# Tail of the last chunk in the Mamba block: output projection, row statistics and transposed-row copy spread over PE, DVE and ACT

A Trainium2 kernel in raw Bass, reviewed for correctness before it was run.

## The reference

~~~python
import numpy as np
import jax
import jax.numpy as jnp
def _softmax(x, axis=-1):
    return jax.nn.softmax(x, axis=axis)
def _gelu(x):
    return jax.nn.gelu(x, approximate=True)
def _silu(x):
    return jax.nn.silu(x)
def _sigmoid(x):
    return jax.nn.sigmoid(x)
def _layernorm(x, axis=-1, eps=1e-05):
    m = jnp.mean(x, axis=axis, keepdims=True)
    v = jnp.var(x, axis=axis, keepdims=True)
    return (x - m) / jnp.sqrt(v + eps)
def _scatter_add(tgt, idx, src, axis=0):
    return tgt.at[idx].add(src)
def _segment_sum(src, seg, n):
    return jax.ops.segment_sum(src, seg, n)
kernel_name = 'mk_seq_preln_d1_jaxref_r4_1d669d'
def setup_inputs(seed: int=0):
    np.random.seed(seed)
    _w = jnp.asarray
    def _L0_attn_setup():
        import jax, jax.numpy as jnp
        import numpy as np
        from jax import lax
        D_STATE = 16
        DT_RANK = 64
        def _layernorm(x, g, b, eps=1e-05):
            mu = jnp.mean(x, axis=-1, keepdims=True)
            var = jnp.var(x, axis=-1, keepdims=True)
            return (x - mu) * lax.rsqrt(var + eps) * g + b
        def _causal_depthwise_conv(x, w, b):
            B, L, C = x.shape
            K = w.shape[-1]
            xc = jnp.transpose(x, (0, 2, 1))
            y = lax.conv_general_dilated(xc, w, window_strides=(1,), padding=[(K - 1, 0)], dimension_numbers=('NCH', 'OIH', 'NCH'), feature_group_count=C)
            return jnp.transpose(y + b[None, :, None], (0, 2, 1))
        def _selective_scan(u, delta, A, Bm, Cm, D):
            Bsz, L, Di = u.shape
            N = A.shape[-1]
            xs = (jnp.transpose(delta, (1, 0, 2)), jnp.transpose(Bm, (1, 0, 2)), jnp.transpose(Cm, (1, 0, 2)), jnp.transpose(u, (1, 0, 2)))
            def step(s, inp):
                d_t, B_t, C_t, u_t = inp
                dA = jnp.exp(d_t[..., None] * A)
                dBu = d_t[..., None] * B_t[:, None, :] * u_t[..., None]
                s = dA * s + dBu
                y_t = jnp.einsum('bdn,bn->bd', s, C_t)
                return (s, y_t)
            s0 = jnp.zeros((Bsz, Di, N), dtype=u.dtype)
            _, ys = lax.scan(step, s0, xs)
            y = jnp.transpose(ys, (1, 0, 2))
            return y + u * D
        def _mamba(h, W_in, conv_w, conv_b, W_xproj, W_dt, b_dt, A_log, D_param, W_out):
            xz = h @ W_in
            x_in, z = jnp.split(xz, 2, axis=-1)
            x_c = jax.nn.silu(_causal_depthwise_conv(x_in, conv_w, conv_b))
            dbc = x_c @ W_xproj
            dt, Bm, Cm = jnp.split(dbc, [DT_RANK, DT_RANK + D_STATE], axis=-1)
            delta = jax.nn.softplus(dt @ W_dt + b_dt)
            A = -jnp.exp(A_log)
            y = _selective_scan(x_c, delta, A, Bm, Cm, D_param)
            y = y * jax.nn.silu(z)
            return y @ W_out
        key = jax.random.key(seed)
        ks = jax.random.split(key, 10)
        B, L, d = (2, 256, 256)
        Di = 2 * d
        inp = {}
        inp['x'] = jax.random.normal(ks[0], (B, L, d), jnp.float32)
        inp['ln_g'] = jnp.ones((d,), jnp.float32)
        inp['ln_b'] = jnp.zeros((d,), jnp.float32)
        inp['W_in'] = jax.random.normal(ks[1], (d, 2 * Di), jnp.float32) / np.sqrt(d)
        inp['conv_w'] = jax.random.normal(ks[2], (Di, 1, 4), jnp.float32) * 0.5
        inp['conv_b'] = jnp.zeros((Di,), jnp.float32)
        inp['W_xproj'] = jax.random.normal(ks[3], (Di, DT_RANK + 2 * D_STATE), jnp.float32) / np.sqrt(Di)
        inp['W_dt'] = jax.random.normal(ks[4], (DT_RANK, Di), jnp.float32) / np.sqrt(DT_RANK)
        inp['b_dt'] = jax.random.normal(ks[5], (Di,), jnp.float32) * 0.1
        inp['A_log'] = jnp.log(jnp.broadcast_to(jnp.arange(1, D_STATE + 1, dtype=jnp.float32), (Di, D_STATE)))
        inp['D_param'] = jnp.ones((Di,), jnp.float32)
        inp['W_out'] = jax.random.normal(ks[6], (Di, d), jnp.float32) / np.sqrt(Di)
        return inp
    _L0_attn_in = _L0_attn_setup()
    def _L0_ffn_setup():
        import jax, jax.numpy as jnp
        import numpy as np
        D_MODEL = 256
        N_EXPERTS = 8
        TOP_K = 2
        LN_EPS = 1e-05
        key = jax.random.key(seed)
        ks = jax.random.split(key, 8)
        B, S, d, E = (2, 512, D_MODEL, N_EXPERTS)
        f = 2 * d
        s_in = 0.02
        return {'x': jax.random.normal(ks[0], (B, S, d), jnp.float32), 'Wg': jax.random.normal(ks[1], (d, E), jnp.float32) * s_in, 'bg': jnp.zeros((E,), jnp.float32), 'W1': jax.random.normal(ks[2], (E, d, f), jnp.float32) * s_in, 'b1': jnp.zeros((E, f), jnp.float32), 'W2': jax.random.normal(ks[3], (E, f, d), jnp.float32) * s_in, 'b2': jnp.zeros((E, d), jnp.float32), 'gamma': jnp.ones((d,), jnp.float32), 'beta': jnp.zeros((d,), jnp.float32)}
    _L0_ffn_in = _L0_ffn_setup()
    _d = {'L0_attn_x': _L0_attn_in['x'], 'L0_attn_ln_g': _L0_attn_in['ln_g'], 'L0_attn_ln_b': _L0_attn_in['ln_b'], 'L0_attn_W_in': _L0_attn_in['W_in'], 'L0_attn_conv_w': _L0_attn_in['conv_w'], 'L0_attn_conv_b': _L0_attn_in['conv_b'], 'L0_attn_W_xproj': _L0_attn_in['W_xproj'], 'L0_attn_W_dt': _L0_attn_in['W_dt'], 'L0_attn_b_dt': _L0_attn_in['b_dt'], 'L0_attn_A_log': _L0_attn_in['A_log'], 'L0_attn_D_param': _L0_attn_in['D_param'], 'L0_attn_W_out': _L0_attn_in['W_out'], 'L0_ffn_Wg': _L0_ffn_in['Wg'], 'L0_ffn_bg': _L0_ffn_in['bg'], 'L0_ffn_W1': _L0_ffn_in['W1'], 'L0_ffn_b1': _L0_ffn_in['b1'], 'L0_ffn_W2': _L0_ffn_in['W2'], 'L0_ffn_b2': _L0_ffn_in['b2'], 'L0_ffn_gamma': _L0_ffn_in['gamma'], 'L0_ffn_beta': _L0_ffn_in['beta']}
    _x0 = _d['L0_attn_x']
    _d['L0_attn_x'] = jax.random.normal(jax.random.fold_in(jax.random.key(seed), 1), (8, 1024, 256), dtype=_x0.dtype)
    del _x0
    return _d
def reference(L0_attn_x, L0_attn_ln_g, L0_attn_ln_b, L0_attn_W_in, L0_attn_conv_w, L0_attn_conv_b, L0_attn_W_xproj, L0_attn_W_dt, L0_attn_b_dt, L0_attn_A_log, L0_attn_D_param, L0_attn_W_out, L0_ffn_Wg, L0_ffn_bg, L0_ffn_W1, L0_ffn_b1, L0_ffn_W2, L0_ffn_b2, L0_ffn_gamma, L0_ffn_beta):
    def _L0_attn_ref(x, ln_g, ln_b, W_in, conv_w, conv_b, W_xproj, W_dt, b_dt, A_log, D_param, W_out):
        import jax, jax.numpy as jnp
        import numpy as np
        from jax import lax
        D_STATE = 16
        DT_RANK = 64
        def _layernorm(x, g, b, eps=1e-05):
            mu = jnp.mean(x, axis=-1, keepdims=True)
            var = jnp.var(x, axis=-1, keepdims=True)
            return (x - mu) * lax.rsqrt(var + eps) * g + b
        def _causal_depthwise_conv(x, w, b):
            B, L, C = x.shape
            K = w.shape[-1]
            xc = jnp.transpose(x, (0, 2, 1))
            y = lax.conv_general_dilated(xc, w, window_strides=(1,), padding=[(K - 1, 0)], dimension_numbers=('NCH', 'OIH', 'NCH'), feature_group_count=C)
            return jnp.transpose(y + b[None, :, None], (0, 2, 1))
        def _selective_scan(u, delta, A, Bm, Cm, D):
            Bsz, L, Di = u.shape
            N = A.shape[-1]
            xs = (jnp.transpose(delta, (1, 0, 2)), jnp.transpose(Bm, (1, 0, 2)), jnp.transpose(Cm, (1, 0, 2)), jnp.transpose(u, (1, 0, 2)))
            def step(s, inp):
                d_t, B_t, C_t, u_t = inp
                dA = jnp.exp(d_t[..., None] * A)
                dBu = d_t[..., None] * B_t[:, None, :] * u_t[..., None]
                s = dA * s + dBu
                y_t = jnp.einsum('bdn,bn->bd', s, C_t)
                return (s, y_t)
            s0 = jnp.zeros((Bsz, Di, N), dtype=u.dtype)
            _, ys = lax.scan(step, s0, xs)
            y = jnp.transpose(ys, (1, 0, 2))
            return y + u * D
        def _mamba(h, W_in, conv_w, conv_b, W_xproj, W_dt, b_dt, A_log, D_param, W_out):
            xz = h @ W_in
            x_in, z = jnp.split(xz, 2, axis=-1)
            x_c = jax.nn.silu(_causal_depthwise_conv(x_in, conv_w, conv_b))
            dbc = x_c @ W_xproj
            dt, Bm, Cm = jnp.split(dbc, [DT_RANK, DT_RANK + D_STATE], axis=-1)
            delta = jax.nn.softplus(dt @ W_dt + b_dt)
            A = -jnp.exp(A_log)
            y = _selective_scan(x_c, delta, A, Bm, Cm, D_param)
            y = y * jax.nn.silu(z)
            return y @ W_out
        h = _layernorm(x, ln_g, ln_b)
        return x + _mamba(h, W_in, conv_w, conv_b, W_xproj, W_dt, b_dt, A_log, D_param, W_out)
    def _L0_ffn_ref(x, Wg, bg, W1, b1, W2, b2, gamma, beta):
        import jax, jax.numpy as jnp
        import numpy as np
        D_MODEL = 256
        N_EXPERTS = 8
        TOP_K = 2
        LN_EPS = 1e-05
        logits = jnp.einsum('bsd,de->bse', x, Wg) + bg
        topk_vals, topk_idx = jax.lax.top_k(logits, TOP_K)
        topk_w = jax.nn.softmax(topk_vals, axis=-1)
        h = jax.nn.relu(jnp.einsum('bsd,edf->bsef', x, W1) + b1)
        eo = jnp.einsum('bsef,efd->bsed', h, W2) + b2
        sel = jnp.take_along_axis(eo, topk_idx[..., None], axis=2)
        mixed = jnp.sum(sel * topk_w[..., None], axis=2)
        y = mixed + x
        mu = jnp.mean(y, axis=-1, keepdims=True)
        var = jnp.mean(jnp.square(y - mu), axis=-1, keepdims=True)
        return gamma * (y - mu) * jax.lax.rsqrt(var + LN_EPS) + beta
    x = L0_attn_x
    x = x + _L0_attn_ref(_layernorm(x, axis=-1), L0_attn_ln_g, L0_attn_ln_b, L0_attn_W_in, L0_attn_conv_w, L0_attn_conv_b, L0_attn_W_xproj, L0_attn_W_dt, L0_attn_b_dt, L0_attn_A_log, L0_attn_D_param, L0_attn_W_out)
    x = x + _L0_ffn_ref(_layernorm(x, axis=-1), L0_ffn_Wg, L0_ffn_bg, L0_ffn_W1, L0_ffn_b1, L0_ffn_W2, L0_ffn_b2, L0_ffn_gamma, L0_ffn_beta)
    return x
_drawn_inputs = setup_inputs
def setup_inputs(seed=0):
    import zlib
    import numpy as np
    out = dict(_drawn_inputs(seed))
    spreads = {'L0_attn_ln_g': (1.0, 0.2),
     'L0_attn_ln_b': (0.0, 0.1),
     'L0_attn_conv_b': (0.0, 0.1),
     'L0_attn_D_param': (1.0, 0.2),
     'L0_ffn_bg': (0.0, 0.515),
     'L0_ffn_b1': (0.0, 0.8),
     'L0_ffn_b2': (0.0, 0.346),
     'L0_ffn_gamma': (1.0, 0.2),
     'L0_ffn_beta': (0.0, 0.1)}
    factors = {'L0_attn_b_dt': 3.025, 'L0_ffn_W1': 2.89}
    for name, (base, spread) in spreads.items():
        noise = np.random.default_rng([zlib.crc32(name.encode()), seed]).standard_normal(out[name].shape)
        drawn = base * np.exp(spread * noise) if base else spread * noise
        out[name] = jnp.asarray(drawn.astype(out[name].dtype))
    for name, factor in factors.items():
        out[name] = (out[name] * factor).astype(out[name].dtype)
    return out
~~~

## The kernel before

This version passed the check below.

Parts that the change does not touch are left out, as marked.

~~~python
from contextlib import ExitStack
import concourse.bass as bass
from concourse import mybir
P = 128
CH = 512
NT = CH // P
EPS = 1e-5
ALU = mybir.AluOpType
ACT = mybir.ActivationFunctionType
AX = mybir.AxisListType
F32 = mybir.dt.float32
I32 = mybir.dt.int32
U32 = mybir.dt.uint32
W1_RING = 4
W1_EARLY = 1
def wait(eng, sem, per, c, k):
    if isinstance(c, int):
        if per * c + k > 0:
            eng.wait_ge(sem, per * c + k)
    else:
        eng.wait_ge(sem, c * per + k)
def wait_apart(eng, passed, waits):
# ... lines 23 to 26 left out
def mamba_moe_kernel(nc, x, ln_g, ln_b, W_in, conv_w, conv_b, W_xproj, W_dt, b_dt, A_log, D_param, W_out,
                     Wg, bg, W1, b1, W2, b2, gamma, beta, out):
    B, L, D = x.shape
    DI = W_in.shape[1] // 2
    G = DI // P
    KD = D // P
    N = A_log.shape[1]
    R = W_dt.shape[0]
    TAPS = conv_w.shape[2]
    HALO = TAPS - 1
    NC = B * L // CH
    assert L == 2 * CH and NC % 2 == 0 and NT == 4 and G == 4 and KD == 2 and R + 2 * N == 96
    E = Wg.shape[1]
    T = NC * NT
    xf = x.rearrange("b l d -> (b l) d")
    x_t = xf.rearrange("(c i p) d -> c p i d", p=P, i=NT)
    x1_dram = nc.dram_tensor("x1_scratch", (B * L, D), F32, kind="Internal").ap()
    x1_t = x1_dram.rearrange("(c i p) d -> c p i d", p=P, i=NT)
    b_dram = nc.dram_tensor("b_scratch", (2, 2 * N, CH), F32, kind="Internal").ap()
    xs_dram = nc.dram_tensor("xs_scratch", (E * xs_region(T) + (E - 1) * P, D + 2), F32, kind="Internal").ap()
    F = W1.shape[2]
    KF = F // P
    with ExitStack() as ctx:
        NTT = 2 * T + E - 1
        ident = ctx.enter_context(nc.sbuf_tensor("ident", [P, P], F32))
        turned_h = ctx.enter_context(nc.sbuf_tensor("turned_h", [P, KD * CH], F32))
# ... lines 53 to 55 left out
        acc_dram = nc.dram_tensor("acc_scratch", ((T + 4) * P, D), F32, kind="Internal").ap()
        order_done = ctx.enter_context(nc.semaphore("order_step"))
        tabs = ctx.enter_context(nc.semaphore("table_step"))
        aside_done = ctx.enter_context(nc.semaphore("aside_done"))
        scat = ctx.enter_context(nc.semaphore("rows_scattered"))
        rows_c = ctx.enter_context(nc.sbuf_tensor("rows_c", [P, N * CH], F32))
        w_in = ctx.enter_context(nc.semaphore("experts_loaded"))
# ... lines 63 to 69 left out
        b_rows = ctx.enter_context(nc.sbuf_tensor("b_rows", [P, (N - 4) * CH], F32))
        delta = ctx.enter_context(nc.sbuf_tensor("delta", [P, G * CH], F32))
        drive_u = ctx.enter_context(nc.sbuf_tensor("drive_u", [P, 2 * CH], F32))
# ... lines 73 to 77 left out
        b1_in = ctx.enter_context(nc.semaphore("b1_loaded"))
        small_in = ctx.enter_context(nc.semaphore("rows_loaded"))
        w1_in = [ctx.enter_context(nc.semaphore(f"w1_loaded{i}")) for i in range(W1_RING)]
# ... lines 81 to 92 left out
def mamba_block(nc, x_t, x1_t, b_dram, ln_g, ln_b, W_in, conv_w, conv_b, W_xproj, W_dt, b_dt, A_log, D_param,
# ... lines 94 to 96 left out
    K_DT = 97
    SG = N * G
    LAST = NC * G - 1
    NA = 5
    NBU = 4
    NWD = 3
    BMS = (2, 5)
    NTP = len(BMS)
    HB = N // 2
    NB = HB - NTP
    E = Wg.shape[1]
    T = NC * NT
    REG = xs_region(T)
    XW = D + 2
    NTT = 2 * T + E - 1
    PADS = E + NTT - 2 * T
    NOWHERE = 1e9
    acc_t = acc_dram[0:T * P, :].rearrange("(c i p) d -> c p i d", p=P, i=NT)
    DIRECT = (1, 4, 7, 10, 13)
    ND = len(DIRECT)
    STAGED = (0, 6, 12)
    cc = rows_c[:].rearrange("p (n t) -> p n t", n=N)
    with ExitStack() as ctx:
        def sb(name, shape, dt=F32):
            return ctx.enter_context(nc.sbuf_tensor(name, shape, dt))
        def sem(name):
            return ctx.enter_context(nc.semaphore(name))
# ... lines 124 to 194 left out
        ps_a = ctx.enter_context(nc.psum_tensor("ps_a", [P, NA, CH], F32))
        ps_y = ctx.enter_context(nc.psum_tensor("ps_y", [P, NT, P], F32))
        ps_p = ctx.enter_context(nc.psum_tensor("ps_p", [P, 2, CH], F32))
# ... lines 198 to 233 left out
        wd_turned = sem("turned_dve")
        wp_turned = sem("turned_pool")
        carry_act = sem("carry_act")
        carry_pool = sem("carry_pool")
        gated = sem("gated")
        x1_out = sem("x1_stored")
        made = sem("masks_made")
        lnr_step = sem("routed_ln_step")
        xn_done = sem("xn_done")
        meta = sem("row_meta_done")
        route = sem("route_step")
        e_done = sem("e_done")
        pad_done = sem("padding_made")
        pad_out = sem("pads_stored")
        counts_made = sem("tail_counts_made")
        NW = 8
        FIRST = [("h", 0), ("h", 1), ("x", 0), ("x", 1), ("x", 2), ("x", 3), ("conv", 3), ("dbc", 0), ("bturn", 0), ("dt", 0),
                 ("dt", 1), ("turnu", 0)]
        START = [("z", 0, 0, 0, 1, 1), ("z", 1, 0, 0, 1, 2), ("z", 2, 0, 1, 1, 3), ("z", 3, 0, 2, 1, 4),
                 ("h", 0, 1, 4, 1, 2), ("h", 1, 1, 5, 1, 2), ("x", 0, 1, 8, 1, 2), ("x", 1, 1, 10, 1, 2),
                 ("turnu", 1, 0, 13, 1, 2)]
        START_DIAGONALS = (2, 3)
        END = [("back", 2, 0, 54, 1, 2)]
        XL_LAST = NC * SG - 14
        OUT_EARLY = NC * SG - 5
        SPIN_FIRST = {"dbc": 8, "bturn": 3, "turnu": 12}
        SPIN_LAST = {"out": 4, "turnx": 14, "logit": 4, "rank": 4}
        STEADY = [("h", 0, 1, 0, 1, 3), ("h", 1, 1, 1, 1, 5), ("back", 3, -1, 6, 1, 3), ("x", 0, 1, 7, 2, 3),
                  ("dt", 2, 0, 8, 1, 2), ("out", 0, -1, 11, 2, 3), ("turnu", 1, 0, 12, 1, 4), ("x", 1, 1, 14, 1, 6),
                  ("out", 1, -1, 16, 2, 6), ("x", 2, 1, 21, 1, 3), ("conv", 0, 1, 22, 1, 2), ("x", 3, 1, 23, 2, 2),
                  ("conv", 1, 1, 23, 4, 6), ("dt", 3, 0, 27, 1, 3), ("conv", 2, 1, 27, 3, 5),
                  ("turnu", 2, 0, 34, 1, 2), ("conv", 3, 1, 32, 4, 7), ("turnx", 0, -1, 37, 1, 4),
                  ("turnx", 1, -1, 37, 1, 4), ("logit", 0, -1, 40, 1, 4), ("dbc", 0, 1, 41, 1, 3),
                  ("bturn", 0, 1, 42, 1, 4), ("back", 1, 0, 42, 1, 4), ("rank", 0, -1, 44, 1, 0),
                  ("back", 0, 0, 45, 1, 2), ("turnu", 3, 0, 46, 1, 2), ("dt", 0, 1, 48, 1, 0), ("dt", 1, 1, 49, 1, 3),
                  ("z", 0, 1, 54, 1, 1), ("z", 1, 1, 57, 1, 2), ("z", 2, 1, 58, 2, 6), ("turnu", 0, 1, 60, 1, 2),
                  ("back", 2, 0, 62, 1, 4), ("z", 3, 1, 61, 2, 5)]
        HALO_AT = 0
        XL_AT = 11
        SILU_U = 41
        SILU_Z = 73
        NORM = (54, 58)
        ADD_DT = ((49, 0), (51, 1), (74, 2), (95, 3))
        RESIDUAL = ((10, 0), (4, 1))
        STATS = (47, 48)
        INV_STD = (51, 54, 55)
        FACTOR = 28
        STATS_X1 = (26, 27)
        INV_STD_X1 = (28, 28)
        FACTOR_X1 = 17
        XN = (34, 38)
        ROUTE = (38, 39, 40, 40, 40, 41, 41, 41, 41, 41, 45, 45, 45, 45)
        EXP_W = (44, 46, 46)
        IDS_0 = 46
        IDS_1 = 58
        SCATTER = ((25, 0, 0), (25, 0, 1), (27, 0, 2), (28, 0, 3), (32, 1, 0), (33, 1, 1), (35, 1, 2), (38, 1, 3))
        DIAGONALS = (54, 57, 61, 63)
        DRIVE = (4, 4, 10, 10)
        KEEP_EARLY = (4, 9)
        GATE = 3
        TURN_D = {9: 0, 11: 1, 14: 2, 15: 3, 19: 4}
        TURN_P = {9: 0, 15: 1, 20: 2}
        SKIP_Y = 7
        WEIGH_P = {5: 0, 8: 1, 10: 2}
        DU_AT = 5
        STEPS = (NC + 2) * SG
        def due(at, offset, d, span=SG):
            c, rest = divmod(at - offset, span)
            return c + d if rest == 0 and 0 <= c + d < NC else None
# ... lines 303 to 315 left out
        place = {(kind, g, q): u for u, (kind, g, q, _, _, _) in enumerate(table)}
        def full(kind, g, q):
            return place[kind, g, q] + 1
        def emptied(kind, g, q):
            u = place[kind, g, q]
            return proj_free[u % 2], u // 2 + 1
        def proj(kind, g, q):
            if (kind, g, q) == ("back", G - 1, NC - 1):
                return ps_a[:, NA - 1, :]
# ... lines 325 to 368 left out
        def _(sync):
            def load_x(q):
                if q > 0:
                    sync.wait_ge(norm_done, q)
                if q >= 3:
                    sync.wait_ge(proj_full, full("logit", 0, q - 3))
                sync.dma_start(xb[:], x_t[q]).then_inc(x_in, 16)
            def load_again(q):
                if q + 2 < NC:
                    sync.wait_ge(proj_full, full("h", 1, q + 2))
                if q > 0:
                    sync.wait_ge(x1_out, 16 * q)
                    sync.wait_ge(xn_done, q)
                sync.dma_start(hx[:], x_t[q]).then_inc(xr_in, 16)
            def store_x1(q):
                for j in range(2):
                    sync.wait_ge(*emptied("out", j, q))
                sync.dma_start(x1_t[q], hx[:]).then_inc(x1_out, 16)
            def store_rows(q):
                sync.wait_ge(xn_done, q + 1)
# ... lines 389 to 391 left out
            def store_bc(q):
                sync.wait_ge(*emptied("dbc", 0, q))
                sync.dma_start(b_dram[q % 2], dbc[R:R + 2 * N, :]).then_inc(b_out, 16)
            def load_b(q, m):
# ... lines 396 to 423 left out
            ):
                with nc.allow_non_contiguous_dma(reason="small weights"):
                    sync.dma_start(dst, src).then_inc(w_in, 16)
            load_x(1)
            store_bc(0)
# ... lines 429 to 453 left out
            for h in range(2):
                sync.wait_ge(wd_done, ND * t + (3, 5)[h])
                sync.wait_ge(wp_done, 3 * t + (2, 3)[h])
                sync.dma_start(*experts[h]).then_inc(w_ready, 16)
            sync.wait_ge(exp_done, NC * SG)
            sync.wait_ge(du_done, NC * G)
            sync.wait_ge(dbu_done, products(t, HB - 1))
            sync.wait_ge(proj_full, full("turnu", G - 1, NC - 1))
            for dst, src, loaded in expert_rows:
                sync.dma_start(dst, src).then_inc(loaded, 16)
            sync.wait_ge(pad_done, 2)
            for j in range(E, PADS):
# ... lines 466 to 484 left out
        def _(dve):
# ... lines 486 to 501 left out
            def route_step(q, j):
# ... lines 503 to 508 left out
                if j == 0:
                    dve.wait_ge(proj_full, full("logit", 0, q))
                    ins = dve.tensor_reduce(mx[:], logits(q), AX.X, ALU.max)
                elif j == 1:
# ... lines 513 to 527 left out
                elif j == 10:
                    dve.wait_ge(proj_full, full("rank", 0, q))
                    ins = dve.tensor_tensor(pick[:], sel[:], ranks(q).unsqueeze(1).broadcast_to([P, 2, NT, E]),
                                            ALU.mult)
# ... lines 532 to 538 left out
            def first_conv(g):
                dve.wait_ge(*emptied("x", g, 0))
                dst = xslot(0, g)
                dve.tensor_scalar(dst, xin[:, g, 0:CH], cw[:, g, 0:1], cb[:, g:g + 1], ALU.mult, ALU.add
# ... lines 543 to 547 left out
            def add_dt(q, g):
                dve.wait_ge(sp_step[g], 3 * q + 3)
                dve.scalar_tensor_tensor(dl[:, g, :], proj("dt", g, q), 0.0, dl[:, g, :], ALU.max, ALU.add
                                         ).then_inc(emptied("dt", g, q)[0], 1)
            def scan(c, g, n):
                t = c * G + g
# ... lines 554 to 559 left out
                if held(n):
# ... lines 561 to 563 left out
                    dst = ss[:, s % 2, n // 3 % 2, :]
                else:
                    dst = ps_a[:, bank(k), :]
                init = 0.0
                if c % 2:
                    init = carry[:, g, n:n + 1]
                    if held(n):
                        dve.wait_ge(carry_pool, 3 * (G * (c // 2) + g) + n // 6 + 1)
                    else:
                        dve.wait_ge(carry_act, kept(k))
                pair = ps_a[:, bank(k), :], dbu[:, k // 2 % NBU, n % 2, :]
                decay, drive = reversed(pair) if n // 2 in BMS else pair
                dve.tensor_tensor_scan(dst, decay, drive, init, ALU.mult, ALU.add).then_inc(scan_done, 1)
            def weigh(t, j):
                n = DIRECT[j]
                k, s = t * N + n, ND * t + j
                dve.wait_ge(scan_done, k + 2)
                if s >= NWD:
                    dve.wait_ge(wd_turned, s - NWD + 1)
                if t % G == 0:
                    for m in {n // 2, (n + 1) // 2}:
                        dve.wait_ge(c_in[m], 16 * (t // G + 1))
                dve.tensor_tensor(wd[:, s % NWD], states(k, 2), cc[:, n:n + 2, :], ALU.mult
                                  ).then_inc(wd_done, 1)
            def gate(t):
                c, g = t // G, t % G
                dve.wait_ge(wd_turned, ND * t + ND)
                dve.wait_ge(wp_turned, 3 * t + 3)
                dve.wait_ge(silu_z, c + 1)
                z = zt[:, c % 2, :, g * P:(g + 1) * P]
                dve.tensor_tensor(z, ps_y[:], z, ALU.mult).then_inc(gated, 1)
            def last_stats():
                q = NC - 1
                dve.wait_ge(rs_done, 3 * q + 1)
                for j in range(2):
                    dve.wait_ge(*emptied("out", j, q))
                    for i in range(2 * j, 2 * j + 2):
                        dve.bn_stats(st[:, i, :], hx[:, i, :]).then_inc(last_step, 1)
                for i in range(NT):
                    dve.wait_ge(last_step, i + 1)
                    dve.bn_aggr(mv[:, i, :], st[:, i, :]).then_inc(last_step, 1)
            def last_rows():
                q = NC - 1
                dve.wait_ge(prm1, q + 1)
                dve.wait_ge(scat, 16 * 2 * NT * q)
                dve.wait_ge(acc_out, 16 * q)
                dve.wait_ge(proj_full, full("turnx", 1, q - 1))
                dve.wait_ge(*emptied("out", 1, q))
                for i in range(2, NT):
                    ins = dve.tensor_scalar(stage[:, i, 0:D], hx[:, i, :], x_ln[:, 0, i:i + 1], x_ln[:, 1, i:i + 1],
                                            ALU.mult, ALU.add)
                ins.then_inc(xn_dve, 1)
            dve.memset(eps[:, 0:1], EPS * EPS).then_inc(zeroed, 1)
            dve.memset(eps[:, 1:2], EPS).then_inc(zeroed, 1)
            stats_a(0)
            stats_b(0)
            dve.memset(ones[:], 1.0).then_inc(zeroed, 1)
            dve.memset(first[:], 1.0).then_inc(zeroed, 1)
            for e in range(E):
                dve.memset(base[:, e:e + 1], float(e * REG)).then_inc(zeroed, 1)
                dve.memset(seen[:, e:e + 1], float(e * REG)).then_inc(zeroed, 1)
            dve.wait_ge(zeroed, 8)
            dve.memset(first[:, :, 0], 0.0).then_inc(zeroed, 1)
            dve.wait_ge(w_conv, 16 * 3)
            dve.wait_ge(made, 1)
            for g in range(G):
                for k in range(TAPS):
                    dve.tensor_scalar(taps[:, g, k, :], ident[:], cw[:, g, k:k + 1], None, ALU.mult)
                ins = dve.tensor_scalar(skipd[:, g, :], ident[:], dp[:, g:g + 1], None, ALU.mult)
            ins.then_inc(const_done, 1)
            for g in range(G - 1):
                first_conv(g)
            stats_a(1)
            stats_b(1)
            dve.wait_ge(prm, 2)
            dve.wait_ge(proj_full, full("h", 1, 0))
            for i in range(NT):
                ins = dve.tensor_scalar(hx[:, i, :], xb[:, i, :], rr[:, 1, 0, i:i + 1], nb[:, 1, 0, i:i + 1],
                                        ALU.mult, ALU.add)
            ins.then_inc(norm_done, 1)
# ... lines 644 to 647 left out
            for at in range(STEPS):
                c, s = divmod(at, SG)
                t, n = divmod(at, N)
                if c < NC:
                    scan(c, s // N, n)
                if at == NC * SG:
                    dve.wait_ge(scan_done, NC * SG)
                    dve.memset(pad[:, 0:D + 1], 0.0).then_inc(pad_done, 1)
                    dve.memset(pad[:, D + 1:], NOWHERE).then_inc(pad_done, 1)
# ... lines 657 to 703 left out
        def _(pool):
# ... lines 705 to 728 left out
            def times_u(t):
# ... lines 730 to 732 left out
                if t >= 2:
                    pool.wait_ge(dbu_done, NB * (t - 1))
                    pool.wait_ge(proj_full, full("turnu", (t - 2) % G, (t - 2) // G))
                pool.wait_ge(*emptied("dt", g, q))
                pool.tensor_tensor(du[:, g % 2, :], dl[:, g, :], xslot(q, g), ALU.mult).then_inc(du_done, 1)
            def times_b(t, m):
# ... lines 739 to 767 left out
            for at in range(STEPS // 2):
# ... lines 769 to 775 left out
                if at == NC * G * HB + 3:
                    pool.wait_ge(scan_done, NC * SG)
                    pool.iota(jf, pattern=[[P, T]], base=0, channel_multiplier=0,
                              allow_small_or_imprecise_dtypes=True).then_inc(counts_made, 1)
# ... lines 780 to 798 left out
        def _(act):
            def set_halo(q):
                if q > 0:
                    act.wait_ge(proj_full, full("conv", 3, q - 1))
                if q == 1:
                    act.wait_ge(conv_step, TAPS * (G - 1))
                if q % 2 == 0:
                    act.memzero(xin[:, :, 0:HALO]).then_inc(halo, 1)
                else:
                    act.copy(xin[:, :, 0:HALO], xin[:, :, CH:CH + HALO]).then_inc(halo, 1)
            def inv_std(q, step):
                r = q % 3
# ... lines 811 to 825 left out
            def stats_x1(q, step):
                if q == NC - 1:
                    return
                if step == 0:
                    for j in range(2):
                        act.wait_ge(*emptied("out", j, q))
                    if q > 0:
                        act.wait_ge(prm1, q)
                    act.mul(nm[:, 1, :], sums[:], -1.0 / D).then_inc(lnr_step, 1)
                else:
                    act.wait_ge(lnr_step, 2 * q + 1)
                    if q > 0:
                        if q < NC - 1:
                            act.wait_ge(scat, 16 * 2 * NT * q)
                        act.wait_ge(acc_out, 16 * q)
                        act.wait_ge(proj_full, full("turnx", 1, q - 1))
                        act.wait_ge(proj_full, full("out", 1, q - 1))
                    junk = rows_from(q, 1)
                    for i in range(NT):
# ... lines 845 to 847 left out
            def inv_std_x1(q, step):
# ... lines 849 to 851 left out
                elif step == 0:
                    act.wait_ge(last_step, 2 * NT)
                    act.wait_ge(prm1, q)
                    act.mul(nm[:, 1, :], mv[:, :, 0], -1.0)
# ... lines 856 to 861 left out
            def normalise(q, tiles):
                r = q % 3
                act.wait_ge(prm, q + 1)
                if q > 0:
                    act.wait_ge(proj_full, full("h", 1, q - 1))
                if q > 2:
                    act.wait_ge(x1_out, 16 * (q - 2))
# ... lines 869 to 874 left out
            def normalise_x1(q, tiles):
                act.wait_ge(prm1, q + 1)
                if q > 0:
                    act.wait_ge(scat, 16 * 2 * NT * q)
                    act.wait_ge(acc_out, 16 * q)
                    act.wait_ge(proj_full, full("turnx", 1, q - 1))
                for i in tiles:
                    ins = act.activation(stage[:, i, 0:D], hx[:, i, :], ACT.Identity, bias=x_ln[:, 1, i:i + 1],
# ... lines 883 to 885 left out
            def row_meta(q, k):
# ... lines 887 to 893 left out
                else:
                    for i in range(NT):
                        act.mul(rows[:, i, D:D + 1], ex[:, i:i + 1], wt[:, i:i + 1])
                act.copy(rows[:, :, D + 1], idf[:, 0, q * NT:(q + 1) * NT]).then_inc(meta, 1)
            def weight_exp(q, step):
                if step == 0:
# ... lines 900 to 909 left out
            def residual_base(q):
# ... lines 911 to 913 left out
                for i in range(NT):
                    ins = act.activation(hx[:, i, :], hx[:, i, :], ACT.Identity, bias=nb[:, r, 1, i:i + 1],
                                         scale=sc[:, r, i:i + 1])
                ins.then_inc(xl_done, 1)
            def empty(kind, g, q):
                act.wait_ge(proj_full, full(kind, g, q))
                src, taken = proj(kind, g, q), emptied(kind, g, q)[0]
                if kind == "h":
                    act.activation(hT[:, g, :], src, ACT.Identity, bias=lnb[:, g:g + 1], scale=lng[:, g:g + 1]
                                   ).then_inc(taken, 1)
                elif kind == "x":
                    if g == 0:
                        act.wait_ge(halo, q + 1)
                    act.copy(xin[:, g, HALO:], src).then_inc(taken, 1)
                elif kind == "z":
                    if g == 0 and q >= 2:
                        act.wait_ge(proj_full, full("out", 1, q - 2))
                    act.copy(zt[:, q % 2, g, :], src).then_inc(taken, 1)
                elif kind == "conv":
                    t = q * G + g
                    if t >= 6:
                        act.wait_ge(gated, t - 6)
                        act.wait_ge(du_done, t - 5)
                    act.activation(xslot(q, g), src, ACT.Identity, bias=cb[:, g:g + 1]).then_inc(taken, 1)
                elif kind == "dbc":
                    act.wait_ge(b_out, 16 * q)
                    if q > 0:
                        act.wait_ge(proj_full, full("bturn", 0, q - 1))
                    act.copy(dbc[0:R + 2 * N, :], src[0:R + 2 * N, :]).then_inc(taken, 1)
                elif kind == "turnx":
                    if g == 0:
                        act.wait_ge(norm_done, min(q + 3, NC))
                        if q > 0:
                            act.wait_ge(proj_full, full("logit", 0, q - 1))
                    act.copy(rT[:, g, :], src).then_inc(taken, 1)
                    if (g, q) == (1, NC - 1):
                        for i in range(NT):
                            act.activation(stage_b[:, i, 0:D], hx[:, i, :], ACT.Identity, bias=x_ln[:, 1, i:i + 1],
                                           scale=x_ln[:, 0, i:i + 1])
                elif kind == "turnu":
                    act.wait_ge(tb_done, 2 * NTP * (q * G + g))
                    act.copy(duT[:].rearrange("p i d -> p (i d)"), src).then_inc(taken, 1)
                elif kind == "bturn":
                    act.wait_ge(dg_done, NTP * q)
                    rows = src[:, 0:NT * 2 * N].rearrange("p (i n) -> p i n", i=NT)
                    for p, b in enumerate(BMS):
                        ins = act.copy(bT[:, :, p, :], rows[:, :, 2 * b:2 * b + 2])
                    ins.then_inc(taken, 1)
                elif kind == "out" and q == NC - 1:
                    act.copy(hx[:, 2 * g:2 * g + 2, :], src.rearrange("p (i d) -> p i d", i=2)).then_inc(taken, 1)
                elif kind == "out":
                    for i in range(2 * g, 2 * g + 2):
                        ins = act.activation(hx[:, i, :], src[:, (i - 2 * g) * D:(i - 2 * g + 1) * D], ACT.Copy,
                                             accum_out=sums[:, i:i + 1])
                    ins.then_inc(taken, 1)
                else:
                    act.copy(zt[:, q % 2, :, g * P:(g + 1) * P], src.rearrange("p (i d) -> p i d", i=NT)
                             ).then_inc(taken, 1)
            def diagonals(q, j):
                p = j // 2
                act.wait_ge(*emptied("bturn", 0, q))
                if q > 0:
                    act.wait_ge(tb_done, 2 * (NTP * (G * q - 1) + p) + 2)
# ... lines 977 to 981 left out
            def soft_abs(q, g):
                act.wait_ge(proj_full, full("dt", g, q))
                if q > 0:
                    act.wait_ge(du_done, (q - 1) * G + g + 1)
                    act.wait_ge(exp_done, ((q - 1) * G + g + 1) * N)
                act.activation(dl[:, g, :], proj("dt", g, q), ACT.Abs).then_inc(sp_step[g], 1)
            def soft_exp(q, g):
                act.wait_ge(sp_step[g], 3 * q + 1)
# ... lines 990 to 993 left out
            def silu_u(q):
                for g in range(G):
                    act.wait_ge(*emptied("conv", g, q))
                for lo, hi in ((q * G % 6, min(q * G % 6 + G, 6)), (0, max(q * G % 6 + G - 6, 0))):
                    if hi > lo:
                        ins = act.activation(xc[:, lo:hi, :], xc[:, lo:hi, :], ACT.Silu)
                ins.then_inc(u_done, 1)
            def silu_gate(q):
                for i in range(NT):
                    act.wait_ge(*emptied("z", i, q))
                act.activation(zt[:, q % 2], zt[:, q % 2], ACT.Silu).then_inc(silu_z, 1)
            def exp_a(c, g, n):
                k = (c * G + g) * N + n
                if n == 0:
                    act.wait_ge(*emptied("dt", g, c))
                dst = ps_a[:, bank(k), :]
                j = before(k)
# ... lines 1011 to 1020 left out
            def keep(k):
                t, n = k // N, k % N
                act.wait_ge(*released(k))
                act.copy(carry[:, t % G, n:n + 2], states(k, 2)[:, :, CH - 1]).then_inc(carry_act, 1)
            def follows(k):
                return next(j for j in range(k + 1, k + N) if bank(j) == bank(k))
# ... lines 1027 to 1038 left out
            for dst, src in ((lng[:], ln_g.rearrange("(k p) -> p k", p=P)), (lnb[:], ln_b.rearrange("(k p) -> p k", p=P))):
                with nc.allow_non_contiguous_dma(reason="small weights"):
                    act.dma_start(dst, src).then_inc(w_first, 16)
            for dst, src in ((cw[:], conv_w.rearrange("(g p) o k -> p g (o k)", p=P)),
                             (dp[:], D_param.rearrange("(g p) -> p g", p=P)),
                             (cb[:], conv_b.rearrange("(g p) -> p g", p=P))):
                with nc.allow_non_contiguous_dma(reason="small weights"):
                    act.dma_start(dst, src).then_inc(w_conv, 16)
            act.preload_act_table_set("natural_log_exp_and_others")
            act.wait_ge(zeroed, 6)
# ... lines 1049 to 1061 left out
            for g in range(G):
# ... lines 1063 to 1066 left out
                else:
                    act.wait_ge(*emptied("conv", 3, 0))
                ins = act.activation(xslot(0, g), xslot(0, g), ACT.Silu)
            ins.then_inc(u_done, 1)
# ... lines 1071 to 1153 left out
        def _(pe):
# ... lines 1155 to 1157 left out
            def project(kind, g, q, part, parts):
# ... lines 1159 to 1169 left out
                elif kind == "x":
                    if g == 0 and part == 0:
                        pe.wait_ge(*emptied("h", 0, q))
                        pe.wait_ge(*emptied("h", 1, q))
                    for k in range(KD * part // parts, KD * (part + 1) // parts):
                        ins = pe.matmul(dst, win[:, k, g * P:(g + 1) * P], hT[:, k, :],
# ... lines 1176 to 1180 left out
                elif kind == "conv":
                    if part == 0:
                        pe.wait_ge(const_done, 1)
                        pe.wait_ge(*emptied("x", g, q))
                    for k in range(TAPS * part // parts, TAPS * (part + 1) // parts):
                        ins = pe.matmul(dst, taps[:, g, k, :], xin[:, g, k:k + CH],
# ... lines 1187 to 1193 left out
                elif kind == "dt":
                    if g == 0:
                        pe.wait_ge(*emptied("dbc", 0, q))
                    ins = pe.matmul(dst, wdt[:, g * P:(g + 1) * P], dbc[:], start=True, stop=True)
                elif kind == "turnx":
# ... lines 1199 to 1204 left out
                elif kind == "logit":
                    for k in range(KD):
                        pe.wait_ge(*emptied("turnx", k, q))
                    pe.matmul(dst[:, 0:NT * E], ones[0:1, :], bgb[:].unsqueeze(1).broadcast_to([1, NT, E]), start=True,
                              stop=False, skip_group_check=True)
# ... lines 1210 to 1232 left out
                elif kind == "bturn":
                    pe.wait_ge(*emptied("dbc", 0, q))
                    for i in range(NT):
                        ins = pe.transpose(dst[:, i * 2 * N:(i + 1) * 2 * N], dbc[R:R + 2 * N, i * P:(i + 1) * P],
# ... lines 1237 to 1241 left out
                else:
                    if part == 0 and g == 0:
                        pe.wait_ge(*emptied("back", 2, q))
                        pe.wait_ge(*emptied("back", 3, q))
                    if q == NC - 1:
                        if part == parts - 1:
# ... lines 1248 to 1256 left out
                if part == parts - 1:
                    ins.then_inc(proj_full, 1)
            def out_part(q, j, groups):
                for i in range(2):
                    dst = proj("out", j, q)[:, i * D:(i + 1) * D]
# ... lines 1262 to 1290 left out
            def drive(t, p, h):
                c, g = t // G, t % G
                k = t * N + 2 * BMS[p] + h
                if h == 0:
                    pe.wait_ge(*emptied("turnu", g, c))
                    pe.wait_ge(dg_done, NTP * c + p + 1)
                    for j in (before(k), before(k + 1)):
                        if j is not None:
                            pe.wait_ge(*released(j))
                            if j // SG % 2 == 0:
                                pe.wait_ge(carry_act, kept(j))
                for i in range(NT):
# ... lines 1303 to 1311 left out
                if t <= LAST:
                    for j in range(2 * NTP):
                        if n == DRIVE[j]:
                            drive(t, j // 2, j % 2)
                    if n == SKIP_Y:
                        begin_y(t)
                    if n in TURN_D:
                        turn_d(t, TURN_D[n])
                    if n in TURN_P:
                        turn_p(t, TURN_P[n])
            pe.wait_ge(made, 1)
            spin(30)
            pe.wait_ge(zeroed, 25)
            pe.wait_ge(made, 2)
            for kind, g in FIRST:
                if (kind, g) == ("x", 0):
                    pe.wait_ge(w_first, 16 * 3)
                if kind in SPIN_FIRST and g == 0:
                    spin(SPIN_FIRST[kind])
                if (kind, g) == ("dbc", 0):
                    pe.wait_ge(w_in, 16 * NW)
                project(kind, g, 0, 0, 1)
            for at in range(STEPS):
                turns(at // N, at % N)
                if at == OUT_EARLY:
                    pe.wait_ge(xl_done, NC)
                    for k in range(G - 1):
                        pe.wait_ge(*emptied("back", k, NC - 1))
                    for j in range(2):
                        out_part(NC - 1, j, range(G - 1))
                for kind, g, d, offset, parts, _, only in uses:
                    for part in range(parts):
                        q = due(at, offset + part, d)
                        if q is not None and there(kind, g, d, q - d, only):
                            project(kind, g, q, part, parts)
def rows_of(t, c):
    return t[c] if isinstance(c, int) else t[bass.ds(c, 1)].rearrange("c p i d -> (c p) i d")
def wait_slot(eng, sem, t, ring, slot, per=16, more=0):
    if isinstance(t, int):
        v = per * (t // ring + 1 + more)
        if v > 0:
            eng.wait_ge(sem, v)
    else:
        wait(eng, sem, per // ring, t, per * (1 + more) - per // ring * slot)
def moe_block(nc, x1_dram, out_t, xs_dram, ident, tabi, aside, tabs, aside_done, scat, order, order_done, acc_dram,
              w1, w1_t, w1_in, w2, w_in, b1r, b1_in, b2b, gm, bt, small_in, NC, D, KD, E, F):
    KF = F // P
    T = NC * NT
    XW = D + 2
    REG = xs_region(T)
    NTT = 2 * T + E - 1
    LAG = 2
    RING = W1_RING
    PEEL = LAG + 5 + (NTT - LAG - 5) % RING
    TURNS = (NTT - PEEL) // RING
    SLICE = NC * NT * D // TURNS
    CT = 2
    W = CT * D
    PIECES = NC * NT // CT
    SLOTS = 6
    LOADS = 16
    BATCHES = [(0, 1), (1, 1), *((c, 2) for c in range(2, PIECES - 2, 2)), (PIECES - 2, 1), (PIECES - 1, 1)]
    acc_t = acc_dram[0:T * P, :].rearrange("(c i p) d -> c p i d", i=NT, p=P)
    assert NC * NT * D == TURNS * SLICE and SLICE % D == 0
    with ExitStack() as ctx:
        def sb(name, shape, dt=F32):
            return ctx.enter_context(nc.sbuf_tensor(name, shape, dt))
        def sem(name):
            return ctx.enter_context(nc.semaphore(name))
# ... lines 1381 to 1397 left out
        ps_x = ctx.enter_context(nc.psum_tensor("e_ps_x", [P, 2, CH], F32))
        ps_h = ctx.enter_context(nc.psum_tensor("e_ps_h", [P, 2, KF, P], F32))
        ps_o = ctx.enter_context(nc.psum_tensor("e_ps_o", [P, 2, CH], F32))
        ps_b = ctx.enter_context(nc.psum_tensor("e_ps_b", [P, 2, CH], F32))
# ... lines 1402 to 1589 left out
        def _(act):
            act.preload_act_table_set("natural_log_exp_and_others")
            def tile_step(s, slot):
                par = slot % 2
                if real(s):
# ... lines 1595 to 1597 left out
                    wait(act, h_full, 1, s, -1)
                    act.copy(xT[:, par].rearrange("p k n -> p (k n)"), ps_x[:, par, 0:KD * P]).then_inc(x_copied, 1)
            def load_x1(i):
                act.wait_ge(x1_up, i + 1)
# ... lines 1602 to 1680 left out
_INS = ['L0_attn_x', 'L0_attn_ln_g', 'L0_attn_ln_b', 'L0_attn_W_in', 'L0_attn_conv_w', 'L0_attn_conv_b',
# ... lines 1682 to 1684 left out
_OUTS = [((8, 1024, 256), 'float32')]
def kernel(**inputs):
# ... lines 1687 to 1692 left out
    for name in _INS:
        a = _np.ascontiguousarray(inputs[name])
        arrays[f"in_{name}_dram"] = a
        args.append(nc.dram_tensor(f"in_{name}_dram", a.shape, _mybir.dt.from_np(a.dtype), kind="ExternalInput").ap())
    for i, (shape, dtype) in enumerate(_OUTS):
        dt = _mybir.dt.from_np(_np.dtype(dtype))
        args.append(nc.dram_tensor(f"out_{i}_dram", shape, dt, kind="ExternalOutput").ap())
# ... lines 1700 to 1704 left out
~~~

## The change

The change shortens the serial tail after the last scan. The two halves of the last output projection start at separate PE steps, so the first half no longer waits for the second's slot in the schedule. DVE takes the last layer-norm statistics straight from the projection's PSUM result instead of waiting for ACT's copy in `hx`. DVE also copies the second half of the last transposed rows, so ACT can go straight on to `stage_b`.

~~~diff
--- before.py
+++ after.py
@@ -254,9 +254,9 @@
                  ("turnu", 1, 0, 13, 1, 2)]
         START_DIAGONALS = (2, 3)
         END = [("back", 2, 0, 54, 1, 2)]
         XL_LAST = NC * SG - 14
-        OUT_EARLY = NC * SG - 5
+        OUT_EARLY = (NC * SG - 8, NC * SG - 5)
         SPIN_FIRST = {"dbc": 8, "bturn": 3, "turnu": 12}
         SPIN_LAST = {"out": 4, "turnx": 14, "logit": 4, "rank": 4}
         STEADY = [("h", 0, 1, 0, 1, 3), ("h", 1, 1, 1, 1, 5), ("back", 3, -1, 6, 1, 3), ("x", 0, 1, 7, 2, 3),
                   ("dt", 2, 0, 8, 1, 2), ("out", 0, -1, 11, 2, 3), ("turnu", 1, 0, 12, 1, 4), ("x", 1, 1, 14, 1, 6),
@@ -595,11 +595,11 @@
             def last_stats():
                 q = NC - 1
                 dve.wait_ge(rs_done, 3 * q + 1)
                 for j in range(2):
-                    dve.wait_ge(*emptied("out", j, q))
-                    for i in range(2 * j, 2 * j + 2):
-                        dve.bn_stats(st[:, i, :], hx[:, i, :]).then_inc(last_step, 1)
+                    dve.wait_ge(proj_full, full("out", j, q))
+                    for i in range(2):
+                        dve.bn_stats(st[:, 2 * j + i, :], proj("out", j, q)[:, i * D:(i + 1) * D]).then_inc(last_step, 1)
                 for i in range(NT):
                     dve.wait_ge(last_step, i + 1)
                     dve.bn_aggr(mv[:, i, :], st[:, i, :]).then_inc(last_step, 1)
             def last_rows():
@@ -612,8 +612,11 @@
                 for i in range(2, NT):
                     ins = dve.tensor_scalar(stage[:, i, 0:D], hx[:, i, :], x_ln[:, 0, i:i + 1], x_ln[:, 1, i:i + 1],
                                             ALU.mult, ALU.add)
                 ins.then_inc(xn_dve, 1)
+                dve.wait_ge(proj_full, full("logit", 0, q - 1))
+                dve.wait_ge(proj_full, full("turnx", 1, q))
+                dve.tensor_copy(rT[:, 1, :], proj("turnx", 1, q)).then_inc(emptied("turnx", 1, q)[0], 1)
             dve.memset(eps[:, 0:1], EPS * EPS).then_inc(zeroed, 1)
             dve.memset(eps[:, 1:2], EPS).then_inc(zeroed, 1)
             stats_a(0)
             stats_b(0)
@@ -944,10 +947,11 @@
                     if g == 0:
                         act.wait_ge(norm_done, min(q + 3, NC))
                         if q > 0:
                             act.wait_ge(proj_full, full("logit", 0, q - 1))
-                    act.copy(rT[:, g, :], src).then_inc(taken, 1)
-                    if (g, q) == (1, NC - 1):
+                    if (g, q) != (1, NC - 1):
+                        act.copy(rT[:, g, :], src).then_inc(taken, 1)
+                    else:
                         for i in range(NT):
                             act.activation(stage_b[:, i, 0:D], hx[:, i, :], ACT.Identity, bias=x_ln[:, 1, i:i + 1],
                                            scale=x_ln[:, 0, i:i + 1])
                 elif kind == "turnu":
@@ -1332,14 +1336,13 @@
                     pe.wait_ge(w_in, 16 * NW)
                 project(kind, g, 0, 0, 1)
             for at in range(STEPS):
                 turns(at // N, at % N)
-                if at == OUT_EARLY:
+                if at in OUT_EARLY:
                     pe.wait_ge(xl_done, NC)
                     for k in range(G - 1):
                         pe.wait_ge(*emptied("back", k, NC - 1))
-                    for j in range(2):
-                        out_part(NC - 1, j, range(G - 1))
+                    out_part(NC - 1, OUT_EARLY.index(at), range(G - 1))
                 for kind, g, d, offset, parts, _, only in uses:
                     for part in range(parts):
                         q = due(at, offset + part, d)
                         if q is not None and there(kind, g, d, q - d, only):
~~~

## The check

The check is the build for the chip, then a run in the instruction-level simulator with its race detector on. The run must end, and the outputs must be finite and agree with the reference within bounds. The ways it can end:

A. it passes
B. a data race: two accesses to the same memory (SBUF, PSUM or DRAM) that nothing orders, a PSUM bank conflict among them
C. a semaphore race: a wait that different increments can meet, or an increment or clear that is not ordered with a wait and can change what the wait sees
D. deadlock or hang: instructions wait on each other for ever, whether the build finds the cycle, the simulator stops, or the run times out
E. NaN or inf turns up in an output or on the way
F. wrong values: finite, but they differ from the reference by more than the check allows
G. a read of memory that was never written or still holds another tile's data, or an access out of bounds
H. the build refuses the kernel: no space, an operand or instruction that the hardware rules do not allow, or a check of the builder such as low-precision accumulation
I. the chip stops the program with an error

## The review, before the run

Constants: `SG` = 64, `N` = 16, `G` = 4, `NC` = 16. Hidden lines limit some checks.

**PSUM banks of `proj("out", j, NC-1)`: least trust.** The old `last_stats` waited for `emptied("out", j, q)`, which ACT raises when its copy is done. It then read `hx` in SBUF.

The new code waits for `proj_full, full("out", j, q)` instead and runs two `bn_stats` on `proj("out", j, q)[:, i*D:(i+1)*D]`. ACT's `empty("out", j, NC-1)` waits for the same count and runs `act.copy(hx[:, 2 * g:2 * g + 2, :], src...)` over the same 512 columns.

So one PE increment releases both engines onto the same 2 KiB bank and the same 128 partitions. No wait in either direction separates them, and this happens for j = 0 and j = 1. A 512-column ACT copy and two 256-column DVE reads each last several hundred ns, so they overlap in time as well.

The Trainium skill's page "PSUM — Partial Sum Buffer" says ScalarE and VectorE may not touch one bank and quadrant together, two reads included. The chip does not arbitrate and returns wrong data with a collision error. Elsewhere the visible code keeps the two apart: `add_dt` waits for ACT's `sp_step`, and `keep` waits for `released(k)` before ACT reads the states. Bytewise it is read against read, so the outcome depends on whether the detector counts bank conflicts between readers.

**Reuse of those banks by PE: safe.** ACT alone raises `emptied("out", ...)`, so that semaphore no longer covers DVE's reads. The next writers are `turnx` 0 and 1. They need `stage`, which needs `prm1`, and `inv_std_x1` waits for `last_step, 2 * NT` = 8. DVE makes exactly 4 + 4 increments, so the reads finish before the transposes.

**Early output halves: slots.** The last uses run `back` 0, `turnu` 3, `back` 2, `back` 3, `out` 0, `out` 1. `back` 3 goes to `ps_a`. `out` 0 follows `back` 2 in its slot, and PE waits for that. `out` 1 follows `turnu` 3, which `drive` already waited for. The accumulations sit in two different banks, and nothing else uses `ps_p` between the two steps.

**Early output halves: deadlock.** The first half moves to offset 56, where n = 8, ahead of the `drive` at n = 10. PE blocks there until ACT empties `back` 2, planned near offset 56 (54 + 2). `xl_done` comes at `NC * SG - 14`, earlier.

Banks of direct pairs are free again only after `weigh`. For exp 13, ACT needs the bank of pair (7, 8), which DVE weighs before scan 10. `weigh` for pair (7, 8) needs turns only up to the previous group's last one, at n = 3, which is already issued.

**`rT[:, 1, :]` from DVE: safe.** PE's last `logit` on chunk `NC-2` precedes `full("turnx", 1, NC-1)`. If `rT` shares `xb`, as the `load_x` waits suggest, the chain through ACT's earlier `turnx` copies carries `norm_done`. The new wait comes after DVE's own `xn_dve` increment, so PE can reach the transpose.

**Counts on `proj_free`: safe.** ACT skips the increment for (1, NC-1) and DVE makes it, so the total is unchanged. ACT's `out` 1 increment is ordered before it through PE. `logit` still waits for both `turnx` counts.

**`hx` and `stage_b`: safe.** `last_rows` still waits for `emptied("out", 1, q)` before it reads tiles 2 and 3. ACT still waits for `turnx` 1 before writing `stage_b`.

**Values: safe.** Tile `2*j+i` matches columns `i*D:(i+1)*D`. The data are fp32, all 256 columns are written, and the copy does not change them. Each DVE operation has one PSUM input.

The one suspicion no line closes is the shared bank.

A 0.40, B 0.51, C 0.02, D 0.04, E 0.005, F 0.01, G 0.005, H 0.005, I 0.005.

Forecast: B.

## The result

The version failed with a data race.

~~~text
PsumBankConflict: PSUM bank conflict (core 0): Activation READ(ps_p) and the earlier DVE READ(ps_p) both use PSUM bank 7, partitions 0-31, and nothing orders them: the earlier instruction is DVE instruction #1861 and engine Activation is only synchronized with DVE instructions through #1859. Two engines may not access one 2048-byte PSUM bank within the same 32-partition quadrant at the same time, reads included and whether or not their bytes overlap (here partitions 0-127 on DVE and 0-127 on Activation): the bank is one single-ported RAM per partition and the hardware does not arbitrate. On trn2 the NEFF runs to completion and NRT reports TRAINIUM_NC_ERROR_TYPE_PSUM_COLLISION (NRT_EXEC_COMPLETED_WITH_ERR, code 1004), a colliding read can return corrupted data and a colliding Activation or DVE write is mostly dropped; measured for every pairing of a PE write, an Activation read or write and a DVE read or write in one block, clean across quadrants and across banks. Order the two with a semaphore wait, or put them on different banks. (neuron-cc's scheduler fences such pairs, in a pass concourse does not run; Tile serializes the accesses to each PSUM bank.)
Prior Instruction I-6490 : DVE BNStats out=[dt.float32@st_set+6:[[24, 128], [1, 6]]] in=[dt.float32@ps_p_set+768:[[1024, 128], [1, 256]]]  update:S[last_stats_step]++1
Current Instruction I-15178 : ACT TensorCopy wait:S[proj_full]>=536 out=[dt.float32@hx_set:[[1024, 128], [1, 512]]] in=[dt.float32@ps_p_set+512:[[1024, 128], [1, 512]]]  update:S[proj_evacuated1]++1
~~~

## The repair

A later version passed the same check. Against the failing version:

~~~diff
--- before.py
+++ after.py
@@ -958,18 +958,19 @@
                     act.wait_ge(tb_done, 2 * NTP * (q * G + g))
                     act.copy(duT[:].rearrange("p i d -> p (i d)"), src).then_inc(taken, 1)
                 elif kind == "bturn":
                     act.wait_ge(dg_done, NTP * q)
                     rows = src[:, 0:NT * 2 * N].rearrange("p (i n) -> p i n", i=NT)
                     for p, b in enumerate(BMS):
                         ins = act.copy(bT[:, :, p, :], rows[:, :, 2 * b:2 * b + 2])
                     ins.then_inc(taken, 1)
                 elif kind == "out" and q == NC - 1:
+                    act.wait_ge(last_step, 2 * g + 2)
                     act.copy(hx[:, 2 * g:2 * g + 2, :], src.rearrange("p (i d) -> p i d", i=2)).then_inc(taken, 1)
                 elif kind == "out":
                     for i in range(2 * g, 2 * g + 2):
                         ins = act.activation(hx[:, i, :], src[:, (i - 2 * g) * D:(i - 2 * g + 1) * D], ACT.Copy,
                                              accum_out=sums[:, i:i + 1])
                     ins.then_inc(taken, 1)
                 else:
                     act.copy(zt[:, q % 2, :, g * P:(g + 1) * P], src.rearrange("p (i d) -> p i d", i=NT)
                              ).then_inc(taken, 1)
~~~

## Why

**The fault.** In the old code the projection's PSUM result had one reader, ACT. Its copy filled `hx` and raised the slot's free semaphore, and DVE's `last_stats` waited for `emptied("out", j, q)` before reading `hx` in SBUF.

The change gave that PSUM result a second reader. DVE now waits with `dve.wait_ge(proj_full, full("out", j, q))` and runs two `bn_stats` on `proj("out", j, q)[:, i * D:(i + 1) * D]`. ACT still enters `empty("out", g, NC - 1)` through `act.wait_ge(proj_full, full(kind, g, q))` and reads all 512 columns of the same region with `act.copy(hx[:, 2 * g:2 * g + 2, :], src...)`. Both engines are released by the same PE increment, and neither waits for the other.

**How the message comes about.**
- `ps_a` has 5 banks of 512 fp32 values, `ps_y` one and `ps_p` two. Allocated in that order from bank 0, they put `ps_p[:, 1, :]` in bank 7, as the tool reports.
- The DVE instruction reads `ps_p` at 768, 256 columns, and writes `st` at +6. A tile's statistics are 6 values, so this is tile 1: `j` = 0, `i` = 1.
- The ACT instruction waits for `proj_full` >= 536, reads `ps_p` at 512 for 512 columns and writes `hx` from +0, so `g` = 0. The count 536 means use 535. That is odd, so it lies in slot 1, which fits the update of `proj_evacuated1`.
- Both run on partitions 0-127, so every quadrant is shared. ACT is synchronised with DVE only through #1859, and this `bn_stats` is #1861.

**The repair.** Its one added line is `act.wait_ge(last_step, 2 * g + 2)`, placed before the copy.
- Each `bn_stats` adds 1 to `last_step`. The two for `j` = 0 bring it to 2 and the two for `j` = 1 bring it to 4. The `bn_aggr` instructions come later in DVE's queue and take it to 8.
- With `g` = 0 ACT waits for 2, and with `g` = 1 for 4. In each case both DVE reads of that half have completed.
- No cycle arises in the printed code. These `bn_stats` wait for `rs_done` and `proj_full`, not for this ACT copy. DVE's wait for `emptied("out", 1, q)` stands in `last_rows`.

This cures the fault, because ACT's read really comes after DVE's. DVE keeps its direct PSUM read, and the cost falls on ACT's copy, which now waits for the statistics. The free semaphore that ACT raises after the copy now also implies that DVE has finished with the slot.

**What has nothing to do with it.** The split of `OUT_EARLY`, DVE's `tensor_copy` into `rT[:, 1, :]` and ACT's skipped copy for `(1, NC - 1)` all stay as they were in the version that passed. That last transposed half moved wholly to DVE, so it still has only one PSUM reader.

**Not settled.** The message names only one conflict. The code gives the `j` = 1 half the same form, and the repair covers it too, but no run shows a report for it. Why the known point is #1859 lies in code not printed. Whether the two reads overlapped in simulated time is not shown: the tool objects to the missing order.

## On a chip

Yes, if the two reads overlap there: the Trainium skill's page "PSUM — Partial Sum Buffer" reports that a ScalarE read and a VectorE read of one bank and quadrant raised the collision error on every execute measured, and that colliding readers mostly got wrong data. Here that could corrupt rows in `hx` or the layer-norm statistics, and a run in which the error is raised ends with status 1004. No run of this kernel on a chip is shown.

## The review in hindsight

The review forecast B and named the cause. The deciding step was to set DVE's new wait beside ACT's unchanged one and conclude that "one PE increment releases both engines onto the same 2 KiB bank". It then applied the rule that two reads also collide.

Two points were weaker. It wrote that the reads each last several hundred ns, "so they overlap in time as well". A shared release does not show when each engine arrives, since DVE also waits for `rs_done` and either queue may be behind. The missing order was enough by itself.

It also left the verdict open with "the outcome depends on whether the detector counts bank conflicts between readers", and gave A 0.40. The PSUM page it cited counts reads against reads, and the detector reported just that. The clearances for `OUT_EARLY`, `rT` and the semaphore counts agree with the repaired version, which kept those lines and passed.

## What to carry to other kernels

When a change makes an engine read a result straight from PSUM instead of from another engine's SBUF copy, list every access to that bank, by every engine, again. Two engines that wait on the same producer count are not ordered with each other by that wait, and on PSUM a read by one engine against a read by another on one bank and quadrant is already a conflict. Make one reader wait for the other's completion count, here `last_step` at 2 and then 4, or leave the bank to a single reader. Then check that whatever frees the bank for its next writer still covers every reader's completion.
